# A change to a kernel

A Trainium2 kernel in raw Bass. Each change is traced through the code before it is run; then its result is given, and at the end why.

## The inputs

From the reference program:

~~~python
kernel_name = 'mk_lm_tower_d1_tok_ids256_r4_71a524'
~~~

The reference program's inputs, by name, type and shape:

~~~text
x: int32 [32, 512]
mask_BS_i0_1: int32 [32, 512]
itok_BS_0_299: int32 [32, 512]
L0_tok_skill_w: float32 [21]
L0_tok_skill_b: float32 [21]
L0_tok_att_w: float32 [21]
L0_tok_att_b: float32 [21]
L0_tok_mast_w: float32 [22]
L0_tok_mast_b: float32 [22]
L0_tok_proj_w: float32 [64, 64]
L0_tok_proj_b: float32 [64]
L0_attn_E: float32 [64, 256]
L0_attn_Dx: float32 [256, 64]
L0_attn_Dy: float32 [256, 64]
L0_ffn_gamma: float32 [64]
L0_ffn_beta: float32 [64]
L0_ffn_Wr: float32 [64, 8]
L0_ffn_br: float32 [8]
L0_ffn_W1: float32 [8, 64, 128]
L0_ffn_b1: float32 [8, 128]
L0_ffn_W2: float32 [8, 128, 64]
L0_ffn_b2: float32 [8, 64]
~~~

## The kernel

This version passes the check below. Parts that the changes do not touch are left out, as marked.

~~~python
from contextlib import ExitStack
import numpy as np
import concourse.bass as bass
from concourse import mybir
F32 = mybir.dt.float32
F16 = mybir.dt.float16
BF16 = mybir.dt.bfloat16
I32 = mybir.dt.int32
U32 = mybir.dt.uint32
ALU = mybir.AluOpType
ACT = mybir.ActivationFunctionType
AX_X = mybir.AxisListType.X
P = 128
B, S = 32, 512
C = S // P
J = B * C
D = 64
NS = 256
NK = NS // P
E = 8
HID = 128
NP = E // 2
SKILLS = 75
D3 = 21
NF = 4
PIECES = 3
KF = NF * PIECES * PIECES
DECAY = 0.97
# ... lines 29 to 31 left out
OFF = [0, 512, 896, 1152]
WIDE = [S - P * sc for sc in range(C)]
CAUSAL = OFF[-1] + WIDE[-1]
GROUP = 8
NG = J // GROUP
# ... lines 37 to 41 left out
    def __init__(self, eng, sem, base=0):
        self.eng, self.sem, self.base, self.n = eng, sem, base, 0
# ... lines 44 to 48 left out
def wait(eng, sem, value):
    if not isinstance(value, int) or value > 0:
        eng.wait_ge(sem, value)
def program(nc, x, r, skill_w, skill_b, att_w, att_b, mast_w, mast_b, proj_w, proj_b, Ea, Dx, Dy, gamma, beta,
            Wr, br, W1, b1, W2, b2, ident, masks, decays, out):
    with ExitStack() as ctx:
        def sb(name, shape, dt=F32):
            return ctx.enter_context(nc.sbuf_tensor(name, shape, dt))
        def sem(name):
            return ctx.enter_context(nc.semaphore(name))
        def scratch(name, shape, dt):
# ... lines 60 to 68 stand in the diff
        ident_f, mask_sb = sb("ident_f", [P, P]), sb("mask_sb", [P, 2 * P])
        causal_f = mask_sb[:, P:2 * P]
        ident_h, ident_b = sb("ident_h", [P, P], F16), sb("ident_b", [P, P], BF16)
        upto_b = sb("upto_b", [P, P], BF16)
        dec = sb("dec", [P, 2 * C + E])
        fold_f = sb("fold_f", [P, D])
        skill_T, right_T = sb("skill_T", [P, J]), sb("right_T", [P, J])
        skill_row = sb("skill_row", [J, P], BF16)
        right_parts = sb("right_parts", [P, J, 4], BF16)
# ... lines 78 to 105 left out
        attempts = sb("attempts", [P, J])
        valid, feat_t = sb("valid", [P, J]), sb("feat_t", [P, J])
        feat = sb("feat", [P, NF, J])
        feat_r = sb("feat_r", [P, NF, J])
        stat_h0 = sb("stat_h0", [P, J, 6])
# ... lines 111 to 120 stand in the diff
        def over(array, at, *shape):
# ... lines 122 to 131 stand in the diff
        st_a, t_a = sb("st_a", [P, C, 6]), sb("t_a", [P, 4, C])
        an = sb("an", [P, C, D])
        a_p, aT = sb("a_p", [P, C, 2 * D], F16), sb("aT", [P, S], F16)
        ys = over(parts_flat, 4 * S, NK, S)
# ... lines 136 to 140 left out
        xc, xc_t = sb("xc", [P, C, D]), sb("xc_t", [P, C, D])
        x_p, xT = sb("x_p", [P, C, 2 * D], F16), sb("xT", [P, S], F16)
        lg, top, top_i = sb("lg", [P, C, E]), sb("top", [P, C, E]), sb("top_i", [P, C, E], U32)
# ... lines 144 to 159 stand in the diff
        pe_tok_T, pe_wT, pe_bias = sem("pe_tok_T"), sem("pe_wT"), sem("pe_bias")
        projT_in, pe_tab, tab_c_in, pe_tabT, tabT_in, pe_g, table_ready = (
            sem("projT_in"), sem("pe_tab"), sem("tab_c_in"), sem("pe_tabT"), sem("tabT_in"), sem("pe_g"),
            sem("table_ready"))
        parts_in, pe_parts, weights_in = sem("parts_in"), sem("pe_parts"), sem("weights_in")
        dve_set = sem("dve_set")
        tok_in = sem("tok_in")
        same_in, pe_counts = sem("same_in"), sem("pe_counts")
# ... lines 168 to 185 stand in the diff
        pool_steps = sem("pool_steps")
        dv_passed = sem("dv_passed")
        po_in, po_ub, po_al, po_xt, po_xc = sem("po_in"), sem("po_ub"), sem("po_al"), sem("po_xt"), sem("po_xc")
# ... lines 189 to 191 left out
        n_bank, h_bank = [mA, mB], [hA, hB]
        tp_h = tp[:, :].bitcast(F16)
        ly_lg = ly[:, 0:C * PIECES * E]
        ly_w = ly[:, 256:512].bitcast(F16)
# ... lines 196 to 201 stand in the diff
        def h_of(b):
            return h_all[:, bass.ds(b * C * D, C * D)].rearrange("p (c d) -> p c d", c=C)
        block = ctx.enter_context(nc.Block())
        @block.sync
        def _(sp):
            sp.dma_start(xi[:], x.rearrange("b (c p) -> (b c) p", p=P)).then_inc(ld_x, 16)
            sp.dma_start(ri[:], r.rearrange("b (c p) -> (b c) p", p=P)).then_inc(ld_x, 16)
            sp.dma_start(ident_f[:], ident).then_inc(ld_c, 16)
            sp.dma_start(mask_sb[:], masks).then_inc(ld_c, 16)
            sp.dma_start(dec[:], decays).then_inc(ld_c, 16)
            sp.dma_start(proj_sb[:], proj_w).then_inc(ld_w, 16)
            sp.dma_start(projb[:], proj_b.unsqueeze(0)).then_inc(ld_w, 16)
            sp.wait_ge(zeroed, 1)
            sp.dma_start(s4[0:D3, 0:1], skill_w.unsqueeze(1)).then_inc(ld_w, 16)
            sp.dma_start(s4[D3:2 * D3, 1:2], att_w.unsqueeze(1)).then_inc(ld_w, 16)
            sp.dma_start(s4[2 * D3:D, 2:3], mast_w.unsqueeze(1)).then_inc(ld_w, 16)
            sp.dma_start(s4[0:D3, 3:4], skill_b.unsqueeze(1)).then_inc(ld_w, 16)
            sp.dma_start(s4[D3:2 * D3, 3:4], att_b.unsqueeze(1)).then_inc(ld_w, 16)
            sp.dma_start(s4[2 * D3:D, 3:4], mast_b.unsqueeze(1)).then_inc(ld_w, 16)
            sp.dma_start(dx_sb[:], Dx.rearrange("(k p) d -> p k d", p=P)).then_inc(ld_w, 16)
            sp.wait_ge(rows_ready, 1)
            sp.dma_start(skill_row_d, skill_row[:]).then_inc(st_rows, 16)
            sp.wait_ge(st_rows, 16)
# ... lines 225 to 231 stand in the diff
            sp.wait_ge(st_table, 16)
            sp.wait_ge(table_zeroed, 1)
            for g in range(PIECES):
                for piece in range(PIECES):
# ... lines 236 to 252 stand in the diff
            for b in range(4):
                load_factor(b)
            with sp.Fori(3, B - 1) as i:
# ... lines 256 to 259 left out
            sp.wait_ge(st_out, 16 * B)
        @block.gpsimd
        def _(pool):
# ... lines 263 to 270 left out
            pool.dma_start(wr_sb[0:D, :], Wr).then_inc(ld_w2, 16)
            pool.dma_start(wr_sb[D:P, :], Wr).then_inc(ld_w2, 16)
# ... lines 273 to 278 stand in the diff
            pool.affine_select(out=low, in_=low, compare_op=ALU.is_ge, fill=0.0, base=0,
                               pattern=[[-2, NP], [-1, 2], [0, D]], channel_multiplier=1).then_inc(pool_steps, 1)
            pool.wait_ge(pool_steps, 2)
            for n, d in enumerate(list(range(1, E)) + list(range(E + 1, 2 * E))):
                pool.affine_select(out=low, in_=low, compare_op=ALU.not_equal, fill=0.0, base=-d,
                                   pattern=[[-2, NP], [-1, 2], [0, D]], channel_multiplier=1).then_inc(pool_steps, 1)
                pool.wait_ge(pool_steps, 3 + n)
            pool.memset(power[:], -0.5).then_inc(pool_steps, 1)
            pool.wait_ge(pool_steps, 2 * E + 1)
# ... lines 288 to 294 stand in the diff
                    .then_inc(po_in, 1)
            def weighted_input(b):
                wait(pool, pe_a, b)
                pool.wait_ge(po_in, b + 1)
                pool.tensor_tensor(ub[:], ub_t[:], wide(u_scale[:, bass.ds(b * C, C)], D), ALU.mult).then_inc(po_ub, 1)
            def attn_low(b):
                pool.wait_ge(ac_ah, b + 1)
                pool.tensor_tensor(a_p[:, :, D:2 * D], an[:], a_p[:, :, 0:D], ALU.subtract).then_inc(po_al, 1)
# ... lines 303 to 305 left out
            def centred(b):
                pool.wait_ge(dv_h, b + 1)
                wait(pool, po_xc, b)
                pool.tensor_tensor(h_scale[:], t_h[:, 2, :], power[:], ALU.pow).then_inc(po_h_scale, 1)
                pool.tensor_tensor(xc_t[:], h_of(b), wide(h_mean[:], D), ALU.subtract).then_inc(po_xt, 1)
                wait(pool, po_xl, b)
# ... lines 312 to 314 left out
            def centred_low(b):
                pool.wait_ge(ac_xh, b + 1)
                pool.tensor_tensor(x_p[:, :, D:2 * D], xc[:], x_p[:, :, 0:D], ALU.subtract).then_inc(po_xl, 1)
            def add_pairs(b, n):
                pool.wait_ge(dv_tm, NP * b + 2 * n + 2)
                wait(pool, po_acc, b)
                pool.tensor_tensor(half[:, n, :], tm[:, 2 * n, :], tm[:, 2 * n + 1, :], ALU.add).then_inc(po_half, 1)
            def add_halves(b):
                pool.wait_ge(po_half, 2 * b + 2)
                wait(pool, pe_fold, b)
                pool.tensor_tensor(acc[:], half[:, 0, :], half[:, 1, :], ALU.add).then_inc(po_acc, 1)
# ... lines 326 to 351 left out
            turn(B - 1, True, True, True, True, False)
            turn(B, False, True, True, True, False)
            turn(B + 1, False, False, True, True, False)
            add_pairs(B - 1, 1)
# ... lines 356 to 382 stand in the diff
                act.activation(pm[:, OFF[sc] + P:OFF[sc] + WIDE[sc]], n_bank[sc % 2][:, P:WIDE[sc]], ACT.Copy)\
                   .then_inc(ac_off, 1)
            def attn_high(b):
                act.wait_ge(dv_an, b + 1)
                wait(act, pe_aT, b)
                act.activation(a_p[:, :, 0:D], an[:], ACT.Copy).then_inc(ac_ah, 1)
            def attn_T(b):
                act.wait_ge(pe_aT, b + 1)
                wait(act, pe_y, NK * b)
                act.activation(aT[:], ly_w[:, :], ACT.Copy).then_inc(ac_aT, 1)
            def centred_high(b):
                act.wait_ge(po_xc, b + 1)
                wait(act, pe_xT, b)
                act.activation(x_p[:, :, 0:D], xc[:], ACT.Copy).then_inc(ac_xh, 1)
            def centred_T(b):
                act.wait_ge(pe_xT, b + 1)
                wait(act, pe_hid, E * b)
                wait(act, pe_lg, b)
                act.activation(xT[:], tp_h[:, 0:S], ACT.Copy).then_inc(ac_xT, 1)
            def gelu(b, e):
                act.wait_ge(pe_hid, E * b + e + 1)
                wait(act, pe_zz, NP * b)
                act.activation(hid[:, e, :], h_bank[e % 2][:, :], ACT.Gelu, bias=b1T[:, e:e + 1],
                               scale=w1_scale[:, e:e + 1]).then_inc(ac_gelu, 1)
            def tanh(b):
                act.wait_ge(dv_gap, b + 1)
                act.activation(tanh_g[:], gap[:], ACT.Tanh, scale=0.5).then_inc(ac_tanh, 1)
            def weights_T(b):
                act.wait_ge(pe_wT2, b + 1)
                wait(act, pe_wb, NP * b)
                act.activation(wT[:], ly_w[0:2 * E, :], ACT.Copy).then_inc(ac_wT, 1)
            def weights_wide(b, q):
                act.wait_ge(pe_wb, NP * b + q + 1)
                wait(act, dv_tm, NP * b - NP + q + 1)
                act.activation(wb[:, q, :], tp[:, :], ACT.Copy).then_inc(ac_wb, 1)
            def z_copy(b):
                act.wait_ge(pe_z, b + 1)
                wait(act, dv_h, b)
                act.activation(z_sb[:], az_z, ACT.Copy).then_inc(ac_z, 1)
            def turn(i, att, res, mlp, done, ahead):
# ... lines 423 to 448 left out
                if att:
                    attn_T(i)
                if mlp:
                    gelu(k, 6)
# ... lines 453 to 465 stand in the diff
            turn(2, True, True, True, False, True)
            with act.Fori(3, B - 1) as i:
                turn(i, True, True, True, True, True)
            turn(B - 1, True, True, True, True, False)
# ... lines 470 to 472 left out
        def _(dve):
            s = Steps(dve, dve_set)
            def op(instruction):
                s.done(instruction)
                s.last()
# ... lines 478 to 501 left out
            dve.tensor_scalar(skill_row[:], xf[:], float(SKILLS), -1.0, ALU.min, ALU.max).then_inc(rows_ready, 1)
            dve.wait_ge(ld_c, 48)
            dve.tensor_copy(ident_h[:], ident_f[:]).then_inc(ids_ready, 1)
            dve.tensor_copy(ident_b[:], ident_f[:]).then_inc(ids_ready, 1)
            op(dve.tensor_copy(upto_b[:], mask_sb[:, 0:P]))
            op(dve.tensor_copy(fold_f[0:D, :], ident_f[0:D, 0:D]))
# ... lines 508 to 514 stand in the diff
            op(dve.tensor_copy(right_T[:], bank[1][:, P:2 * P]))
            op(dve.memset(right_parts[:], 1.0))
            op(dve.tensor_copy(right_parts[:, :, 1], right_T[:]))
# ... lines 518 to 569 stand in the diff
            dve.wait_ge(pe_tab, 1)
            op(dve.tensor_copy(table[:, 0:D], bank[3][0:NF, 0:D]))
            op(dve.tensor_reduce(table_m[:], table[:, 0:D], AX_X, ALU.add))
            op(dve.tensor_scalar(table_m[:], table_m[:], 1.0 / D, None, ALU.mult))
            dve.tensor_scalar(table_c[:], table[:, 0:D], table_m[:, 0:1], None, ALU.subtract).then_inc(tab_c_in, 1)
            dve.wait_ge(pe_tabT, 1)
            dve.tensor_copy(table_cT[:], bank[3][0:D, D:D + NF]).then_inc(tabT_in, 1)
# ... lines 577 to 586 left out
            dve.tensor_scalar(bet_wide[:], bet_wide[:], bet[:, 0:1], None, ALU.add).then_inc(wide_beta, 1)
# ... lines 588 to 619 left out
            op(dve.tensor_tensor(eT[:], eT[:], wide(e_mean[:], D), ALU.subtract))
            op(dve.tensor_tensor(eT[:], eT[:], wide(dy_scale[:, 0:NK], D), ALU.mult))
            dve.wait_ge(pe_parts, 1)
# ... lines 623 to 647 stand in the diff
            s.last()
            op(dve.tensor_scalar(feat_t[:], var_h0[:], EPS, None, ALU.add))
            rsqrt(rstd[:], feat_t[:], newton[:], s)
# ... lines 651 to 665 stand in the diff
            op(dve.tensor_tensor_scan(row_any, row_nz, row_one, 0.0, ALU.max, ALU.add))
            op(dve.tensor_copy(row_one[:, 3:S], row_any[:, 0:S - 3]))
            op(dve.tensor_tensor(row_w, row_w, row_one, ALU.max))
            op(dve.tensor_scalar(row_one, row_one, -grow, grow, ALU.mult, ALU.add))
            op(dve.tensor_tensor_scan(row_any, row_one, row_w, 0.0, ALU.mult, ALU.add))
            op(dve.memset(row_d, 0.0))
            op(dve.tensor_scalar(row_d[:, 1:S], row_any[:, 0:S - 1], 1.0, DECAY, ALU.min, ALU.mult))
# ... lines 673 to 696 stand in the diff
                wait(dve, pe_a, b)
                dve.tensor_tensor(pm[:, OFF[sc]:OFF[sc] + P], n_bank[sc % 2][:, 0:P], causal_f, ALU.mult)\
                   .then_inc(dv_diag, 1)
            def finish(b):
                dve.wait_ge(pe_fold, b + 1)
                wait(dve, st_out, 16 * b)
# ... lines 703 to 707 left out
            def attn_scale(b, s):
# ... lines 709 to 722 left out
                wait(dve, po_al, b)
# ... lines 724 to 727 left out
            def gate(b, k):
                dve.wait_ge(pe_y, NK * b + k + 1)
                wait(dve, pe_z, b)
# ... lines 731 to 745 left out
            def z_var(b, s):
                s.last()
                dve.tensor_tensor(t_z[:, 2, :], t_z[:, 0, :], t_z[:, 1, :], ALU.add).then_inc(dv_var_z, 1)
# ... lines 749 to 780 left out
            def largest(b, s):
                s.last()
                dve.nop().then_inc(dv_passed, 1)
                for c in range(C):
                    s.done(dve.max(top[:, c, :], lg[:, c, :]))
            def which(b, s):
                s.last()
                dve.tensor_tensor(gap[:], top[:, :, 0], top[:, :, 1], ALU.subtract).then_inc(dv_gap, 1)
# ... lines 789 to 807 left out
            def weight_high(b, s):
                s.last()
                wait(dve, pe_wT2, b)
                s.done(dve.tensor_copy(w_p[:, :, 0:E], pick[:, 0]))
            def weight_low(b, s):
                s.last()
                dve.tensor_tensor(w_p[:, :, E:2 * E], pick[:, 0], w_p[:, :, 0:E], ALU.subtract).then_inc(dv_w, 1)
            def weigh(b, q):
                dve.wait_ge(pe_zz, NP * b + q + 1)
                dve.wait_ge(ac_wb, NP * b + q + 1)
                wait(dve, po_acc, b)
                dve.scalar_tensor_tensor(tm[:, q, :], zb[:, :], b2_pair[:, q:q + 1], wb[:, q, :], ALU.add, ALU.mult)\
                   .then_inc(dv_tm, 1)
            def turn(i, att, res, mlp, done, ahead):
# ... lines 822 to 831 left out
                if att:
                    diagonal(i, 0)
                    diagonal(i, 1)
                if mlp:
                    softmax(k, m)
                if res:
# ... lines 838 to 859 stand in the diff
                    attn_scale(i, a)
                if done:
# ... lines 862 to 886 left out
        def _(pe):
            pe.wait_ge(ld_c, 48)
            pe.wait_ge(ints_f, 2)
            pe.transpose(bank[1][:, 0:P], xf[:], ident_f[:])
            pe.transpose(bank[1][:, P:2 * P], rf[:], ident_f[:]).then_inc(pe_tok_T, 1)
            pe.wait_ge(ld_w, 16 * 9)
            pe.transpose(bank[2][0:D, 0:D], proj_sb[:], ident_f[0:D, 0:D])
# ... lines 894 to 914 stand in the diff
            pe.transpose(bank[3][0:D, D:D + NF], table_c[:], ident_f[0:NF, 0:NF]).then_inc(pe_tabT, 1)
            pe.wait_ge(tabT_in, 1)
            pe.matmul(bank[3][0:NF, P:P + NS], table_cT[:], dxT[:], start=True, stop=True).then_inc(pe_g, 1)
# ... lines 918 to 931 left out
            for part in range(2):
# ... lines 933 to 935 left out
                for k in range(NK):
                    at = (part * NK + k) * P
# ... lines 938 to 996 stand in the diff
                if sc >= 2:
                    pe.wait_ge(dv_diag, C * b + sc - 1)
                    pe.wait_ge(ac_off, (C - 1) * b + sc - 1)
                for k in range(NK):
# ... lines 1001 to 1003 left out
            def values(b):
                pe.wait_ge(dv_diag, C * (b + 1))
                pe.wait_ge(ac_off, (C - 1) * (b + 1))
                pe.wait_ge(po_ub, b + 1)
                wait(pe, ac_z, b)
                for tc in range(C):
                    for sc in range(tc + 1):
                        at = OFF[sc] + P * (tc - sc)
# ... lines 1012 to 1014 left out
            def attn_T(b):
                pe.wait_ge(po_al, b + 1)
                pe.wait_ge(ac_ah, b + 1)
                wait(pe, ac_wT, b - 1)
                wait(pe, dv_out, b - 2)
# ... lines 1020 to 1022 left out
            def y_core(b):
                pe.wait_ge(ac_aT, b + 1)
# ... lines 1025 to 1028 left out
            def z_out(b):
                pe.wait_ge(dv_y, NK * (b + 1))
# ... lines 1031 to 1035 left out
            def centred_T(b):
                pe.wait_ge(po_xl, b + 1)
                wait(pe, ac_wb, NP * b)
# ... lines 1039 to 1041 left out
            def logits(b, att):
                pe.wait_ge(ac_xT, b + 1)
                if att:
                    pe.wait_ge(ac_aT, b + 2)
# ... lines 1046 to 1075 left out
            def fold(b):
                pe.wait_ge(po_acc, b + 1)
                if isinstance(b, int):
                    pe.wait_ge(ac_wT, min(b + 2, B))
# ... lines 1080 to 1085 left out
            def turn(i, att, res, mlp, done, ahead):
# ... lines 1087 to 1130 left out
                    centred_T(r)
                if mlp:
                    expert_out(k, 3)
# ... lines 1134 to 1139 stand in the diff
            turn(2, True, True, True, False, True)
            with pe.Fori(3, B - 1) as i:
# ... lines 1142 to 1149 left out
def constants():
    row, col = np.arange(P)[:, None], np.arange(P)[None, :]
# ... lines 1152 to 1171 left out
~~~

## The check

Each version is built for the chip and then run in the instruction-level simulator with its race detector on. The run must end, and the outputs must be finite and agree with the reference within bounds. A version can fail by a data race, a semaphore race, a deadlock, NaN or inf, wrong values, a read of memory that it has not written, or a refusal by the build. The simulator fills memory that was never written with NaN and refuses most reads of bytes that still belong to an earlier tile. The race detector takes semaphore waits and drains, with what follows from them, as order. Queue order serves between TensorE's matmuls and transposes, except in the row-tile case below; on another engine it does not order a compute instruction's write after an earlier compute instruction's read, whatever the distance. It also counts as data races, when nothing orders them, two engines on one PSUM bank and 32-partition quadrant, reads included; two matmuls from different row tiles of one tiling mode into one bank and quadrant; and two Pool instructions in which different Q7 cores both read or both write the same 16 partitions, the cores being counted from each operand's start partition. A wait on an engine's compute instruction covers its earlier compute instructions. Most reads of SBUF or PSUM bytes last written under another tensor's name are refused, padding included.

## Change 1, to the kernel above

~~~diff
--- before.py
+++ after.py
@@ -60,9 +60,8 @@
             return nc.dram_tensor(name, shape, dt, kind="Internal").ap()
         bank = [ctx.enter_context(nc.psum_tensor(f"bank{n}", [P, 512], F32)) for n in range(8)]
         skill_row_d = scratch("skill_row_d", (J, P), BF16)
-        upd_sum_d = scratch("upd_sum_d", (J, P), F32)
-        recip_d = scratch("recip_d", (B, S), F32)
-        factor_d = scratch("factor_d", (B, S), F32)
+        upd_d = scratch("upd_d", (J, 2, P), F32)
+        factor_d = scratch("factor_d", (B, 2, S), F32)
         table_d = scratch("table_d", (NF, PIECES, D + NS), BF16)
         xi, ri = sb("xi", [J, P], I32), sb("ri", [J, P], I32)
         xf, rf = sb("xf", [J, P]), sb("rf", [J, P])
@@ -111,10 +110,10 @@
         mean_h0, var_h0 = sb("mean_h0", [P, J]), sb("var_h0", [P, J])
         rstd, u_scale = sb("rstd", [P, J]), sb("u_scale", [P, J])
         newton = sb("newton", [P, J])
-        upd_sum, recip_T = sb("upd_sum", [P, J]), sb("recip_T", [P, J])
-        upd_sum_T, recip_j = sb("upd_sum_T", [J, P]), sb("recip_j", [J, P])
+        stat_g = sb("stat_g", [P, 2, GROUP, 6])
+        upd_sum, upd_T = sb("upd_sum", [P, J]), sb("upd_T", [J, 2, P])
         h_all = sb("h_all", [P, J * D])
-        rows_or_scaled = sb("rows_or_scaled", [P, J * P], BF16)
+        skill_rows = sb("skill_rows", [P, J * P], BF16)
         feat_parts = sb("feat_parts", [P, J, P], BF16)
         feat_k = sb("feat_k", [P, J * P], BF16)
         same = sb("same", [P, 2, CAUSAL], BF16)
@@ -122,10 +121,10 @@
             n = int(np.prod(shape))
             flat = array.bitcast(F32)[:, at:at + n]
             return flat.rearrange("p (a b) -> p a b", a=shape[0]) if len(shape) == 2 else flat
-        row_u, row_w, row_nz, row_any, row_one, row_d = [over(feat_k[0:B, :], n * S, S) for n in range(6)]
+        row_u, row_w, row_nz, row_any, row_one, row_d, row_rstd = [over(skill_rows[0:B, :], n * S, S) for n in range(7)]
         parts_flat = feat_parts[:].rearrange("p j n -> p (j n)")
         relu_b = over(parts_flat, 0, NK, S)
-        factor = sb("factor", [P, S])
+        factor = sb("factor", [P, 2, S])
         xs = over(parts_flat, 2 * S, NK, S)
         pm = over(parts_flat, 9 * S, CAUSAL)
         ub, ub_t = sb("ub", [P, C, D]), sb("ub_t", [P, C, D])
@@ -144,16 +143,16 @@
         gap, tanh_g, wgt = sb("gap", [P, C]), sb("tanh_g", [P, C]), sb("wgt", [P, 2, C])
         pick = sb("pick", [P, 2, C, E])
         w_p, wT = sb("w_p", [P, C, 2 * E], F16), sb("wT", [2 * E, S], F16)
-        wb = over(feat_k[:], E * S, NP, S)
-        hid = over(feat_k[:], 0, E, S)
-        tm = over(feat_k[:], (E + NP) * S, NP, S)
+        wb = over(skill_rows[:], E * S, NP, S)
+        hid = over(skill_rows[:], 0, E, S)
+        tm = over(skill_rows[:], (E + NP) * S, NP, S)
         half, acc = over(parts_flat, 6 * S, 2, S), over(parts_flat, 8 * S, S)
         o_sb = sb("o_sb", [P, C, D])
         ld_x, ld_c, ld_w, ld_w2 = sem("ld_x"), sem("ld_c"), sem("ld_w"), sem("ld_w2")
         ld_rows = [sem(f"ld_rows{n}") for n in range(4)]
-        ld_table, ld_row_u, ld_recip, ld_factor = sem("ld_table"), sem("ld_row_u"), sem("ld_recip"), sem("ld_factor")
-        st_rows, st_table, st_upd, st_recip, st_out = (sem("st_rows"), sem("st_table"), sem("st_upd"),
-                                                       sem("st_recip"), sem("st_out"))
+        ld_table, ld_row_u, ld_factor = sem("ld_table"), sem("ld_row_u"), sem("ld_factor")
+        st_rows, st_table, st_upd, st_factor, st_out = (sem("st_rows"), sem("st_table"), sem("st_upd"),
+                                                        sem("st_factor"), sem("st_out"))
         zeroed, table_zeroed = sem("zeroed"), sem("table_zeroed")
         ints_f, rows_ready, sel_ready = sem("ints_f"), sem("rows_ready"), sem("sel_ready")
         ids_ready, gammas_in, wide_beta = sem("ids_ready"), sem("gammas_in"), sem("wide_beta")
@@ -168,18 +167,18 @@
         feats_in, pe_featT, featT_in = sem("feats_in"), sem("pe_featT"), sem("featT_in")
         pe_h0, pe_g2 = sem("pe_h0"), sem("pe_g2")
         h0_in, sum_a, sum_v, h0_stats = sem("h0_in"), sem("sum_a"), sem("sum_v"), sem("h0_stats")
-        upd_in, pe_updT, updT_in, pe_recT = sem("upd_in"), sem("pe_updT"), sem("updT_in"), sem("pe_recT")
-        scalars_in, recip_ready = sem("scalars_in"), sem("recip_ready")
-        scaled_in, pe_scT, scT_in = sem("scaled_in"), sem("pe_scT"), sem("scT_in")
+        h0_bn, parts_zeroed = sem("h0_bn"), sem("parts_zeroed")
+        upd_in, pe_updT, updT_in = sem("upd_in"), sem("pe_updT"), sem("updT_in")
+        factors_in, scales_in = sem("factors_in"), sem("scales_in")
         pe_pre, pe_s, pe_a, pe_aT, pe_y, pe_z = (sem("pe_pre"), sem("pe_s"), sem("pe_a"), sem("pe_aT"), sem("pe_y"),
                                                  sem("pe_z"))
         pe_xT, pe_lg, pe_hid, pe_zz, pe_wT2, pe_wb, pe_fold = (
             sem("pe_xT"), sem("pe_lg"), sem("pe_hid"), sem("pe_zz"), sem("pe_wT2"), sem("pe_wb"), sem("pe_fold"))
-        ac_relu, ac_off, ac_ah, ac_aT, ac_xh, ac_xT = (sem("ac_relu"), sem("ac_off"), sem("ac_ah"), sem("ac_aT"),
-                                                       sem("ac_xh"), sem("ac_xT"))
+        ac_off, ac_ah, ac_aT, ac_xh, ac_xT = sem("ac_off"), sem("ac_ah"), sem("ac_aT"), sem("ac_xh"), sem("ac_xT")
         ac_gelu, ac_tanh, ac_wT, ac_wb = sem("ac_gelu"), sem("ac_tanh"), sem("ac_wT"), sem("ac_wb")
         ac_z = sem("ac_z")
         dv_x, dv_diag, dv_an, dv_y, dv_h = sem("dv_x"), sem("dv_diag"), sem("dv_an"), sem("dv_y"), sem("dv_h")
+        dv_relu = sem("dv_relu")
         dv_gap, dv_w, dv_tm, dv_out, dv_lg = sem("dv_gap"), sem("dv_w"), sem("dv_tm"), sem("dv_out"), sem("dv_lg")
         dv_var_z = sem("dv_var_z")
         att_steps, res_steps, mlp_steps = sem("att_steps"), sem("res_steps"), sem("mlp_steps")
@@ -196,6 +195,7 @@
         ly_y = ly[:, 256:512]
         az_a = az[:, 0:C * D].rearrange("p (c d) -> p c d", c=C)
         az_z = az[:, C * D:2 * C * D].rearrange("p (c d) -> p c d", c=C)
+        feat_bank, h0_bank = [bank[0], bank[6]], [bank[1], bank[7]]
         counts = bank[0][:, :].rearrange("p (j k) -> p j k", k=4)
         def wide(ap, n):
             return ap.unsqueeze(2).to_broadcast([ap.shape[0], ap.shape[1], n])
@@ -225,7 +225,7 @@
             rows = skill_row_d.rearrange("j p -> (j p)").unsqueeze(0)
             n = J * P // 4
             for q in range(4):
-                sp.dma_start(rows_or_scaled[:, q * n:(q + 1) * n],
+                sp.dma_start(skill_rows[:, q * n:(q + 1) * n],
                              rows[:, q * n:(q + 1) * n].to_broadcast([P, n])).then_inc(ld_rows[q], 16)
             sp.wait_ge(table_ready, 1)
             sp.dma_start(table_d, table_p[:]).then_inc(st_table, 16)
@@ -236,17 +236,20 @@
                     row = NF * (PIECES * g + piece)
                     sp.dma_start(table_k[row:row + NF, :], table_d[:, g, :]).then_inc(ld_table, 16)
             sp.wait_ge(updT_in, 1)
-            sp.dma_start(upd_sum_d, upd_sum_T[:]).then_inc(st_upd, 16)
+            sp.dma_start(upd_d, upd_T[:]).then_inc(st_upd, 16)
             sp.wait_ge(st_upd, 16)
-            sp.dma_start(row_u, upd_sum_d.rearrange("(b c) p -> b (c p)", c=C)).then_inc(ld_row_u, 16)
-            sp.wait_ge(scalars_in, 1)
-            sp.dma_start(recip_d, row_w).then_inc(st_recip, 16)
-            sp.dma_start(factor_d, row_nz).then_inc(st_recip, 16)
-            sp.wait_ge(st_recip, 32)
-            sp.dma_start(recip_j[:], recip_d.rearrange("b (c p) -> (b c) p", p=P)).then_inc(ld_recip, 16)
+            for n, row in enumerate((row_u, row_rstd)):
+                sp.dma_start(row.rearrange("b (c p) -> b c p", p=P),
+                             upd_d[:, n, :].rearrange("(b c) p -> b c p", c=C)).then_inc(ld_row_u, 16)
+            sp.wait_ge(factors_in, 1)
+            sp.dma_start(factor_d[:, 0, :], row_nz).then_inc(st_factor, 16)
+            sp.dma_start(factor_d[:, 1, :], row_w).then_inc(st_factor, 16)
+            sp.wait_ge(st_factor, 32)
             def load_factor(b):
                 wait(sp, dv_x, 2 * b)
-                sp.dma_start(factor[:], factor_d[bass.ds(b, 1), :].to_broadcast([P, S])).then_inc(ld_factor, 16)
+                row = factor_d[bass.ds(b, 1)].rearrange("o two t -> o (two t)")
+                sp.dma_start(factor[:].rearrange("p two t -> p (two t)"), row.to_broadcast([P, 2 * S]))\
+                  .then_inc(ld_factor, 16)
             def store(b):
                 sp.wait_ge(dv_out, b + 1)
                 sp.dma_start(out[bass.ds(b, 1)].rearrange("o (c p) d -> p (o c) d", p=P), o_sb[:]).then_inc(st_out, 16)
@@ -273,6 +276,7 @@
             pool.dma_start(br_sb[:], br.unsqueeze(0).to_broadcast([P, E])).then_inc(ld_w2, 16)
             pool.dma_start(w2_sb[:], W2.rearrange("e h d -> h e d")).then_inc(ld_w2, 16)
             pool.dma_start(b2_sb[:], b2.rearrange("(q two) d -> q (two d)", two=2)).then_inc(ld_w2, 16)
+            pool.memset(feat_parts[:].rearrange("p j n -> p (j n)").bitcast(U32), 0).then_inc(parts_zeroed, 1)
             pool.memset(sel[:], 1.0).then_inc(pool_steps, 1)
             pool.wait_ge(pool_steps, 1)
             low = sel[:, :, :].rearrange("k q (two m) -> k q two m", two=2)
@@ -288,7 +292,7 @@
             pool.nop().then_inc(sel_ready, 1)
             def centred_input(b):
                 if isinstance(b, int) and b == 0:
-                    pool.wait_ge(scaled_in, 1)
+                    pool.wait_ge(scales_in, 1)
                     pool.wait_ge(h0_in, NG)
                 wait(pool, po_ub, b)
                 pool.tensor_tensor(ub_t[:], h_of(b), wide(mean_h0[:, bass.ds(b * C, C)], D), ALU.subtract)\
@@ -356,27 +360,21 @@
             add_halves(B - 1)
         @block.scalar
         def _(act):
-            def group(g):
+            act.wait_ge(ld_c, 48)
+            act.activation(tanh_g[:], dec[:, 0:C], ACT.Gelu)
+            def group(g, side):
                 act.wait_ge(pe_h0, g + 1)
-                act.activation(h_all[:, bass.ds(g * GROUP * D, GROUP * D)], bank[1][:, :], ACT.Copy)\
+                act.activation(h_all[:, bass.ds(g * GROUP * D, GROUP * D)], h0_bank[side][:, :], ACT.Copy)\
                    .then_inc(h0_in, 1)
-                for n in range(0, GROUP // 2, 2):
+                for n in range(GROUP // 2 - 1):
                     act.wait_ge(pe_g2, (GROUP // 2) * g + n + 1)
                     for k in range(2):
                         pre = bank[2 + n][:, k * NS:(k + 1) * NS]
                         act.activation(pre, pre, ACT.Relu,
                                        accum_out=upd_sum[:, bass.ds(g * GROUP + 2 * n + k, 1)]).then_inc(sum_a, 1)
-            with act.Fori(0, NG) as g:
-                group(g)
-            with act.Fori(0, NG // 2) as g:
-                act.wait_ge(pe_scT, 2 * g + 1)
-                act.activation(rows_or_scaled[:, bass.ds(g * 2 * GROUP * P, GROUP * P)], bank[0][:, :].bitcast(BF16),
-                               ACT.Copy).then_inc(scT_in, 1)
-            def relu(b):
-                wait(act, dv_x, NK * b)
-                for k in range(NK):
-                    act.wait_ge(pe_pre, NK * b + k + 1)
-                    act.activation(relu_b[:, k, :], n_bank[k][:, :], ACT.Relu).then_inc(ac_relu, 1)
+            with act.Fori(0, NG // 2) as pair:
+                group(2 * pair, 0)
+                group(2 * pair + 1, 1)
             def off_diagonal(b, sc):
                 act.wait_ge(dv_diag, C * b + sc + 1)
                 wait(act, pe_a, b)
@@ -453,13 +451,10 @@
                     weights_wide(k, 2)
                     gelu(k, 7)
                     weights_wide(k, 3)
-                if ahead:
-                    relu(i + 1)
                 if res:
                     centred_T(r)
                 if att:
                     z_copy(i)
-            relu(0)
             act.wait_ge(weights_in, 1)
             turn(0, True, False, False, False, True)
             turn(1, True, True, False, False, True)
@@ -508,7 +503,6 @@
             op(dve.tensor_copy(fold_f[D:P, :], ident_f[D:P, D:P]))
             op(dve.memset(ones_row[:], 0.0))
             dve.memset(ones_row[:, NF - 1:NF], 1.0).then_inc(ids_ready, 1)
-            dve.memset(feat_parts[:].rearrange("p j n -> p (j n)").bitcast(U32), 0).then_inc(ids_ready, 1)
             dve.memset(table_k[:], 0.0).then_inc(table_zeroed, 1)
             dve.wait_ge(pe_tok_T, 1)
             op(dve.tensor_copy(skill_T[:], bank[1][:, 0:P]))
@@ -518,52 +512,6 @@
             op(dve.tensor_tensor(feat_t[:], right_T[:], right_parts[:, :, 1], ALU.subtract))
             op(dve.tensor_copy(right_parts[:, :, 2], feat_t[:]))
             dve.tensor_tensor(right_parts[:, :, 3], feat_t[:], right_parts[:, :, 2], ALU.subtract).then_inc(tok_in, 1)
-            def equal(b, side):
-                wait(dve, pe_counts, b - 1)
-                for sc in range(C):
-                    row = bass.ds(b * S + sc * P, P)
-                    mine = skill_T[:, bass.ds(b * C + sc, 1)]
-                    last = dve.scalar_tensor_tensor(same[:, side, OFF[sc]:OFF[sc] + P], rows_or_scaled[:, row], mine,
-                                                    upto_b[:], ALU.is_equal, ALU.mult)
-                    if sc < C - 1:
-                        rest = bass.ds(b * S + (sc + 1) * P, WIDE[sc] - P)
-                        last.then_inc(same_in, 1)
-                        last = dve.tensor_scalar(same[:, side, OFF[sc] + P:OFF[sc] + WIDE[sc]],
-                                                 rows_or_scaled[:, rest], mine, None, ALU.is_equal)
-                    last.then_inc(same_in, 1)
-            for q in range(4):
-                dve.wait_ge(ld_rows[q], 16)
-                n = B // 8
-                if q == 0:
-                    equal(0, 0)
-                    equal(1, 1)
-                with dve.Fori(max(1, n * q), n * (q + 1)) as pair:
-                    equal(2 * pair, 0)
-                    equal(2 * pair + 1, 1)
-            op(dve.tensor_scalar(valid[:], skill_T[:], 0.0, None, ALU.is_ge))
-            op(dve.scalar_tensor_tensor(valid[:], skill_T[:], float(SKILLS), valid[:], ALU.is_lt, ALU.mult))
-            dve.wait_ge(pe_counts, B)
-            op(dve.tensor_copy(attempts[:], counts[:, :, 0]))
-            op(dve.tensor_scalar(feat_t[:], attempts[:], 1.0, None, ALU.max))
-            op(dve.reciprocal(feat_t[:], feat_t[:]))
-            op(dve.tensor_reduce(newton[:], counts[:, :, 1:4], AX_X, ALU.add))
-            op(dve.tensor_tensor(feat_t[:], feat_t[:], newton[:], ALU.mult))
-            op(dve.tensor_tensor(feat[:, 0, :], skill_T[:], valid[:], ALU.mult))
-            op(dve.tensor_tensor(feat[:, 1, :], attempts[:], valid[:], ALU.mult))
-            op(dve.tensor_tensor(feat[:, 2, :], feat_t[:], valid[:], ALU.mult))
-            op(dve.tensor_copy(feat[:, 3, :], valid[:]))
-            def cut(source):
-                for piece in range(PIECES):
-                    at = feat_parts[:, :, NF * piece:NF * (piece + 1)].rearrange("p j f -> p f j")
-                    op(dve.tensor_copy(at, source))
-                    if piece < PIECES - 1:
-                        op(dve.tensor_tensor(feat_r[:], source, at, ALU.subtract))
-                        source = feat_r[:]
-                n = NF * PIECES
-                op(dve.tensor_copy(feat_parts[:, :, n:2 * n], feat_parts[:, :, 0:n]))
-                op(dve.tensor_copy(feat_parts[:, :, 2 * n:3 * n], feat_parts[:, :, 0:n]))
-            cut(feat[:])
-            dve.nop().then_inc(feats_in, 1)
             dve.wait_ge(pe_wT, 1)
             dve.tensor_copy(projT[:], bank[2][0:D, 0:D]).then_inc(projT_in, 1)
             op(dve.tensor_copy(dxT[:], bank[2][0:D, D:D + NS]))
@@ -623,25 +571,86 @@
             op(dve.tensor_copy(w1k[:, 0].rearrange("p e h -> p (e h)"), bank[2][:, :].bitcast(F16)))
             op(dve.tensor_copy(w1k[:, 1].rearrange("p e h -> p (e h)"), bank[3][:, :].bitcast(F16)))
             dve.tensor_copy(dyT[:].rearrange("p k n -> p (k n)"), bank[4][:, 0:NS].bitcast(F16)).then_inc(weights_in, 1)
-            def group(g):
+            def equal(b, side):
+                wait(dve, pe_counts, b - 1)
+                for sc in range(C):
+                    row = bass.ds(b * S + sc * P, P)
+                    mine = skill_T[:, bass.ds(b * C + sc, 1)]
+                    last = dve.scalar_tensor_tensor(same[:, side, OFF[sc]:OFF[sc] + P], skill_rows[:, row], mine,
+                                                    upto_b[:], ALU.is_equal, ALU.mult)
+                    if sc < C - 1:
+                        rest = bass.ds(b * S + (sc + 1) * P, WIDE[sc] - P)
+                        last.then_inc(same_in, 1)
+                        last = dve.tensor_scalar(same[:, side, OFF[sc] + P:OFF[sc] + WIDE[sc]],
+                                                 skill_rows[:, rest], mine, None, ALU.is_equal)
+                    last.then_inc(same_in, 1)
+            for q in range(4):
+                dve.wait_ge(ld_rows[q], 16)
+                n = B // 8
+                if q == 0:
+                    equal(0, 0)
+                    equal(1, 1)
+                with dve.Fori(max(1, n * q), n * (q + 1)) as pair:
+                    equal(2 * pair, 0)
+                    equal(2 * pair + 1, 1)
+            op(dve.tensor_scalar(valid[:], skill_T[:], 0.0, None, ALU.is_ge))
+            op(dve.scalar_tensor_tensor(valid[:], skill_T[:], float(SKILLS), valid[:], ALU.is_lt, ALU.mult))
+            dve.wait_ge(pe_counts, B)
+            op(dve.tensor_copy(attempts[:], counts[:, :, 0]))
+            op(dve.tensor_scalar(feat_t[:], attempts[:], 1.0, None, ALU.max))
+            op(dve.reciprocal(feat_t[:], feat_t[:]))
+            op(dve.tensor_reduce(newton[:], counts[:, :, 1:4], AX_X, ALU.add))
+            op(dve.tensor_tensor(feat_t[:], feat_t[:], newton[:], ALU.mult))
+            op(dve.tensor_tensor(feat[:, 0, :], skill_T[:], valid[:], ALU.mult))
+            op(dve.tensor_tensor(feat[:, 1, :], attempts[:], valid[:], ALU.mult))
+            op(dve.tensor_tensor(feat[:, 2, :], feat_t[:], valid[:], ALU.mult))
+            op(dve.tensor_copy(feat[:, 3, :], valid[:]))
+            def cut(source):
+                for piece in range(PIECES):
+                    at = feat_parts[:, :, NF * piece:NF * (piece + 1)].rearrange("p j f -> p f j")
+                    op(dve.tensor_copy(at, source))
+                    if piece < PIECES - 1:
+                        op(dve.tensor_tensor(feat_r[:], source, at, ALU.subtract))
+                        source = feat_r[:]
+                n = NF * PIECES
+                op(dve.tensor_copy(feat_parts[:, :, n:2 * n], feat_parts[:, :, 0:n]))
+                op(dve.tensor_copy(feat_parts[:, :, 2 * n:3 * n], feat_parts[:, :, 0:n]))
+            dve.wait_ge(parts_zeroed, 1)
+            cut(feat[:])
+            dve.nop().then_inc(feats_in, 1)
+            def features(g, side):
                 dve.wait_ge(pe_featT, g + 1)
-                dve.tensor_copy(feat_k[:, bass.ds(g * GROUP * P, GROUP * P)], bank[0][:, :].bitcast(BF16))\
+                dve.tensor_copy(feat_k[:, bass.ds(g * GROUP * P, GROUP * P)], feat_bank[side][:, :].bitcast(BF16))\
                    .then_inc(featT_in, 1)
+            def group(g, side):
                 dve.wait_ge(h0_in, g + 1)
+                wait(dve, h0_stats, g - 1)
                 for n in range(GROUP):
-                    at = stat_h0[:, bass.ds(g * GROUP + n, 1), :].rearrange("p o k -> p (o k)")
-                    dve.bn_stats(at, h_all[:, bass.ds((g * GROUP + n) * D, D)]).then_inc(h0_stats, 1)
-                for n in range(1, GROUP // 2, 2):
-                    dve.wait_ge(pe_g2, (GROUP // 2) * g + n + 1)
-                    for k in range(2):
-                        pre = bank[2 + n][:, k * NS:(k + 1) * NS]
-                        dve.tensor_scalar(pre, pre, 0.0, None, ALU.max, ALU.add,
-                                          accum_out=upd_sum[:, bass.ds(g * GROUP + 2 * n + k, 1)]).then_inc(sum_v, 1)
-            with dve.Fori(0, NG) as g:
-                group(g)
-            dve.wait_ge(h0_stats, J)
-            dve.wait_ge(sum_v, J // 2)
-            dve.wait_ge(sum_a, J // 2)
+                    dve.bn_stats(stat_g[:, side, n, :], h0_bank[side][:, n * D:(n + 1) * D]).then_inc(h0_bn, 1)
+                dve.wait_ge(pe_g2, (GROUP // 2) * (g + 1))
+                for k in range(2):
+                    at = g * GROUP + GROUP - 2 + k
+                    pre = bank[5][:, k * NS:(k + 1) * NS]
+                    dve.tensor_scalar(pre, pre, 0.0, None, ALU.max, ALU.add,
+                                      accum_out=upd_sum[:, bass.ds(at, 1)]).then_inc(sum_v, 1)
+                dve.wait_ge(h0_bn, GROUP * (g + 1))
+                dve.tensor_copy(stat_h0[:, bass.ds(g * GROUP, GROUP), :], stat_g[:, side]).then_inc(h0_stats, 1)
+            features(0, 0)
+            features(1, 1)
+            group(0, 0)
+            features(2, 0)
+            group(1, 1)
+            with dve.Fori(1, NG // 2 - 1) as pair:
+                features(2 * pair + 1, 1)
+                group(2 * pair, 0)
+                features(2 * pair + 2, 0)
+                group(2 * pair + 1, 1)
+            features(NG - 1, 1)
+            group(NG - 2, 0)
+            group(NG - 1, 1)
+            dve.wait_ge(h0_stats, NG)
+            dve.wait_ge(sum_v, 2 * NG)
+            dve.wait_ge(sum_a, (GROUP - 2) * NG)
             mean(stat_h0, mean_h0[:], feat_t[:], s)
             s.last()
             variance(stat_h0, var_h0[:], feat_t[:], s)
@@ -651,15 +660,16 @@
             s.last()
             dve.tensor_tensor(upd_sum[:], upd_sum[:], rstd[:], ALU.mult).then_inc(upd_in, 1)
             op(dve.tensor_scalar(feat_t[:], var_h0[:], 1.0 + EPS, EPS * EPS, ALU.mult, ALU.add))
+            dve.wait_ge(pe_updT, 1)
+            dve.tensor_copy(upd_T[:].rearrange("j two p -> j (two p)"), bank[1][:, 0:2 * P]).then_inc(updT_in, 1)
             rsqrt(u_scale[:], feat_t[:], newton[:], s)
             s.last()
             op(dve.tensor_tensor(u_scale[:].rearrange("p (b c) -> p b c", c=C),
                                  u_scale[:].rearrange("p (b c) -> p b c", c=C),
                                  dec[:, 0:C].unsqueeze(1).to_broadcast([P, B, C]), ALU.mult))
-            dve.wait_ge(pe_updT, 1)
-            dve.tensor_copy(upd_sum_T[:], bank[1][:, 0:P]).then_inc(updT_in, 1)
+            dve.nop().then_inc(scales_in, 1)
             grow = DECAY / L1_EPS
-            dve.wait_ge(ld_row_u, 16)
+            dve.wait_ge(ld_row_u, 32)
             op(dve.tensor_scalar(row_w, row_u, 1.0 / L1_EPS, 1.0, ALU.mult, ALU.min))
             op(dve.tensor_scalar(row_nz, row_u, 0.0, None, ALU.is_gt))
             op(dve.memset(row_one, 0.0))
@@ -673,24 +683,19 @@
             op(dve.tensor_tensor(row_d, row_d, row_u, ALU.add))
             op(dve.tensor_scalar(row_d, row_d, L1_EPS, None, ALU.max))
             op(dve.reciprocal(row_w, row_d))
-            dve.tensor_scalar(row_nz, row_w, DECAY, None, ALU.mult).then_inc(scalars_in, 1)
-            dve.wait_ge(pe_recT, 1)
-            op(dve.tensor_tensor(recip_T[:], rstd[:], bank[1][:, P:2 * P], ALU.mult))
-            for f in range(NF):
-                op(dve.tensor_tensor(feat[:, f, :], feat[:, f, :], recip_T[:], ALU.mult))
-            cut(feat[:])
-            dve.nop().then_inc(scaled_in, 1)
-            with dve.Fori(0, NG // 2) as g:
-                dve.wait_ge(pe_scT, 2 * g + 2)
-                dve.tensor_copy(rows_or_scaled[:, bass.ds((2 * g + 1) * GROUP * P, GROUP * P)],
-                                bank[1][:, :].bitcast(BF16)).then_inc(scT_in, 1)
+            op(dve.tensor_scalar(row_nz, row_w, DECAY, None, ALU.mult))
+            dve.tensor_tensor(row_w, row_w, row_rstd, ALU.mult).then_inc(factors_in, 1)
             def scan(b):
                 dve.wait_ge(ld_factor, 16 * (b + 1))
                 wait(dve, pe_s, C * b)
                 wait(dve, dv_y, NK * b)
                 for k in range(NK):
-                    dve.wait_ge(ac_relu, NK * b + k + 1)
-                    dve.tensor_tensor_scan(xs[:, k, :], factor[:], relu_b[:, k, :], 0.0, ALU.mult, ALU.add)\
+                    dve.wait_ge(pe_pre, NK * b + k + 1)
+                    dve.scalar_tensor_tensor(relu_b[:, k, :], n_bank[k][:, :], 0.0, factor[:, 1, :], ALU.max, ALU.mult)\
+                       .then_inc(dv_relu, 1)
+                for k in range(NK):
+                    dve.wait_ge(dv_relu, NK * b + k + 1)
+                    dve.tensor_tensor_scan(xs[:, k, :], factor[:, 0, :], relu_b[:, k, :], 0.0, ALU.mult, ALU.add)\
                        .then_inc(dv_x, 1)
             def diagonal(b, sc):
                 dve.wait_ge(pe_s, C * b + sc + 1)
@@ -838,22 +843,22 @@
                     residual(r, n)
                 if mlp:
                     place(k, m)
+                if att:
+                    diagonal(i, 2)
                 if res:
                     h_stats(r, n)
                 if mlp:
                     merge(k, m)
+                if att:
+                    diagonal(i, 3)
                 if res:
                     h_halves(r, n)
-                if att:
-                    diagonal(i, 2)
                 if mlp:
                     weight_high(k, m)
                 if res:
                     h_parts(r, n)
                 if mlp:
                     weight_low(k, m)
-                if att:
-                    diagonal(i, 3)
                 if res:
                     h_var(r, n)
                 if att:
@@ -894,21 +899,8 @@
             for k in range(NK):
                 last = pe.transpose(bank[2][0:D, D + k * P:D + (k + 1) * P], dx_sb[:, k, :], ident_f[:])
             last.then_inc(pe_wT, 1)
-            def count(b, side):
-                pe.wait_ge(same_in, (2 * C - 1) * (b + 1))
-                for tc in range(C):
-                    for sc in range(tc + 1):
-                        at = OFF[sc] + P * (tc - sc)
-                        last = pe.matmul(bank[0][:, bass.ds((b * C + tc) * 4, 4)], same[:, side, at:at + P],
-                                         right_parts[:, bass.ds(b * C + sc, 1), :].rearrange("p o k -> p (o k)"),
-                                         start=(sc == 0), stop=(sc == tc))
-                last.then_inc(pe_counts, 1)
-            pe.wait_ge(tok_in, 1)
-            with pe.Fori(0, B // 2) as pair:
-                count(2 * pair, 0)
-                count(2 * pair + 1, 1)
             pe.wait_ge(projT_in, 1)
-            pe.wait_ge(ids_ready, 4)
+            pe.wait_ge(ids_ready, 3)
             pe.matmul(bank[3][0:NF, 0:D], s4[:], projT[:], start=True, stop=False)
             pe.matmul(bank[3][0:NF, 0:D], ones_row[:], projb[:], start=False, stop=True).then_inc(pe_tab, 1)
             pe.wait_ge(tab_c_in, 1)
@@ -938,59 +930,68 @@
                     last = pe.transpose(bank[4][:, :].bitcast(F16)[:, at:at + P],
                                         dy_p[:, part, k].rearrange("n u d -> n (u d)"), ident_h[:])
             last.then_inc(pe_parts, 1)
-            def group(g, first):
-                if first:
-                    pe.wait_ge(feats_in, 1)
-                    pe.wait_ge(weights_in, 1)
+            def count(b, side):
+                pe.wait_ge(same_in, (2 * C - 1) * (b + 1))
+                for tc in range(C):
+                    for sc in range(tc + 1):
+                        at = OFF[sc] + P * (tc - sc)
+                        last = pe.matmul(bank[0][:, bass.ds((b * C + tc) * 4, 4)], same[:, side, at:at + P],
+                                         right_parts[:, bass.ds(b * C + sc, 1), :].rearrange("p o k -> p (o k)"),
+                                         start=(sc == 0), stop=(sc == tc))
+                last.then_inc(pe_counts, 1)
+            pe.wait_ge(tok_in, 1)
+            with pe.Fori(0, B // 2) as pair:
+                count(2 * pair, 0)
+                count(2 * pair + 1, 1)
+            def features(g, side):
+                wait(pe, featT_in, g - 1)
                 for n in range(GROUP):
-                    last = pe.transpose(bank[0][:, :].bitcast(BF16)[:, n * P:(n + 1) * P],
+                    last = pe.transpose(feat_bank[side][:, :].bitcast(BF16)[:, n * P:(n + 1) * P],
                                         feat_parts[:, bass.ds(g * GROUP + n, 1), :].rearrange("p o k -> p (o k)"),
                                         ident_b[:])
                 last.then_inc(pe_featT, 1)
+            def group(g, side):
                 pe.wait_ge(featT_in, g + 1)
-                if first:
-                    pe.wait_ge(ld_table, 16 * PIECES * PIECES)
-                else:
-                    pe.wait_ge(h0_in, g)
+                wait(pe, h0_bn, GROUP * (g - 1))
                 for n in range(GROUP):
-                    last = pe.matmul(bank[1][:, n * D:(n + 1) * D], feat_k[:, bass.ds((g * GROUP + n) * P, P)],
+                    last = pe.matmul(h0_bank[side][:, n * D:(n + 1) * D], feat_k[:, bass.ds((g * GROUP + n) * P, P)],
                                      table_k[:, 0:D], start=True, stop=True)
                 last.then_inc(pe_h0, 1)
                 for n in range(GROUP // 2):
-                    if not first:
-                        pe.wait_ge([sum_a, sum_v][n % 2], (GROUP // 2) * (g - 1) + 2 * (n // 2) + 2)
+                    if n < GROUP // 2 - 1:
+                        wait(pe, sum_a, (GROUP - 2) * g + (2 * n + 2 - (GROUP - 2)) if not isinstance(g, int) or g
+                             else 0)
+                    else:
+                        wait(pe, sum_v, 2 * g)
                     for k in range(2):
                         last = pe.matmul(bank[2 + n][:, k * NS:(k + 1) * NS],
                                          feat_k[:, bass.ds((g * GROUP + 2 * n + k) * P, P)],
                                          table_k[:, D:D + NS], start=True, stop=True)
                     last.then_inc(pe_g2, 1)
-            group(0, True)
-            with pe.Fori(1, NG) as g:
-                group(g, False)
+            pe.wait_ge(feats_in, 1)
+            pe.wait_ge(weights_in, 1)
+            pe.wait_ge(ld_table, 16 * PIECES * PIECES)
+            features(0, 0)
+            features(1, 1)
+            group(0, 0)
+            features(2, 0)
+            group(1, 1)
+            with pe.Fori(1, NG // 2 - 1) as pair:
+                features(2 * pair + 1, 1)
+                group(2 * pair, 0)
+                features(2 * pair + 2, 0)
+                group(2 * pair + 1, 1)
+            features(NG - 1, 1)
+            group(NG - 2, 0)
+            group(NG - 1, 1)
             pe.wait_ge(upd_in, 1)
-            pe.transpose(bank[1][:, 0:P], upd_sum[:], ident_f[:]).then_inc(pe_updT, 1)
-            pe.wait_ge(ld_recip, 16)
-            pe.transpose(bank[1][:, P:2 * P], recip_j[:], ident_f[:]).then_inc(pe_recT, 1)
-            pe.wait_ge(scaled_in, 1)
-            def scaled(g, side, first):
-                if not first:
-                    pe.wait_ge(scT_in, 2 * g)
-                for n in range(GROUP):
-                    last = pe.transpose(bank[side][:, :].bitcast(BF16)[:, n * P:(n + 1) * P],
-                                        feat_parts[:, bass.ds((2 * g + side) * GROUP + n, 1), :]
-                                        .rearrange("p o k -> p (o k)"), ident_b[:])
-                last.then_inc(pe_scT, 1)
-            scaled(0, 0, True)
-            scaled(0, 1, True)
-            with pe.Fori(1, NG // 2) as g:
-                scaled(g, 0, False)
-                scaled(g, 1, False)
-            pe.wait_ge(scT_in, NG)
+            pe.transpose(bank[1][:, 0:P], upd_sum[:], ident_f[:])
+            pe.transpose(bank[1][:, P:2 * P], rstd[:], ident_f[:]).then_inc(pe_updT, 1)
             def update(b):
                 for k in range(NK):
                     wait(pe, dv_y, NK * b + (k + 1 - NK))
                     pe.matmul(n_bank[k][:, :], table_k[:, D + k * P:D + (k + 1) * P],
-                              rows_or_scaled[:, bass.ds(b * S, S)], start=True, stop=True).then_inc(pe_pre, 1)
+                              feat_k[:, bass.ds(b * S, S)], start=True, stop=True).then_inc(pe_pre, 1)
             def scores(b, sc):
                 if sc == 0:
                     pe.wait_ge(dv_x, NK * (b + 1))
@@ -1134,6 +1135,7 @@
                 if res:
                     logits(r, att)
             pe.wait_ge(sel_ready, 1)
+            pe.wait_ge(updT_in, 1)
             update(0)
             turn(0, True, False, False, False, True)
             turn(1, True, True, False, False, True)
~~~

### Trace

1. Hunks in order.
   - DRAM scratch: `upd_d` (J,2,P) and `factor_d` (B,2,S) replace three buffers.
   - SBUF: `stat_g`, `upd_T` and `skill_rows` are new names. `recip_T` and `recip_j` go. The `row_*` views (now seven), `wb`, `hid` and `tm` move onto `skill_rows`. `factor` doubles.
   - Semaphores: `h0_bn`, `parts_zeroed`, `factors_in`, `scales_in`, `st_factor` and `dv_relu` come. `ac_relu`, `scT_in` and others go.
   - `feat_bank` = banks 0, 6; `h0_bank` = banks 1, 7.
   - SP: new `upd_d`, `row_rstd` and `factor_d` traffic.
   - Pool: takes over the `feat_parts` memset and waits `scales_in`.
   - ACT: an early Gelu into `tanh_g`; three of four sum banks; relu removed.
   - DVE: counting moves after weight preparation; `features`/`group` are pipelined; `scan` does its own relu; diagonals 2 and 3 move up.
   - PE: counting moves; groups are pipelined; `update` reads `feat_k`.

2. Views on `skill_rows`. A row holds 128·128·2 = 32768 bytes. Seven rows of 512 floats take 14336. `hid` takes 0–16384, `wb` to 24576, `tm` to 32768, so all fit under one name. Could DMA into `row_u` overwrite bytes `equal` still reads? No, SP waits `updT_in`, an increment on a DVE compute instruction after every `equal`, and a wait on an engine's compute instruction covers its earlier compute instructions. Could `hid` overwrite `row_nz` while SP reads it? `gelu` hangs on `pe_hid`, behind `ac_xT`, behind `dv_x`, behind `ld_factor`, issued after `sp.wait_ge(st_factor, 32)`. Closed.

3. `feat_k` is no longer overlaid, which it needs since `update(b)` reads `feat_k[:, bass.ds(b * S, S)]` to the last batch. PE's last group waits `featT_in` 16, so all 16 groups are written.

4. Zeroing moved to Pool. Who orders the memset before `cut`? `dve.wait_ge(parts_zeroed, 1)`, and PE follows through `feats_in`. `ids_ready` loses one of four increments, and the PE wait drops to 3: `ident_h`, `ident_b`, `ones_row`. The count agrees. The new memset signals `parts_zeroed`, so `pool_steps` counts stand.

5. Counting after weight preparation. Can it deadlock? PE preparation waits on DVE preparation and DMA, none printed on `same_in`. DVE preparation waits `pe_wT`, `pe_tab`, `pe_tabT`, `pe_parts`, all now ahead of `count` on PE. SP's table loads need `table_ready` from DVE and `table_zeroed`. No cycle in printed lines. `features(0, 0)` overwrites bank 0 after `feats_in`, past the DVE reads of `counts`.

6. PE pipeline, NG = 16. Order is F0 F1 G0 F2 G1, then for pair 1..6 F(2p+1) G(2p) F(2p+2) G(2p+1), then F15 G14 G15. Each index occurs once, and DVE has the same order.
   - F2 reuses bank 0 and waits `featT_in` 1: group 0 copied. F3 waits 2 for bank 6. F15 waits 14: group 13 copied.
   - G2 reuses bank 1 with `h0_bn` 8, group 0's statistics. G14 waits 104 = 8·13, through group 12.
   - ACT also reads that bank, and PE no longer waits `h0_in`. DVE waits `h0_in` g+1 before `bn_stats`, so `h0_bn` carries ACT's read too. It also keeps ACT and DVE apart in the bank.
   - `sum_a` for G1: 2, 4, 6, matching group 0's three banks. For G14, n = 0: 84 − 4 = 80 = 78 + 2. `sum_v` for G1 is 2, for bank 5.
   - G0's conditional gives 0, which `wait` skips.

7. DVE side. `stat_g[:, side]` is rewritten two groups later; does queue order serve? It would not, but `wait(dve, h0_stats, g - 1)` proves the copy of g−2 finished. The copy waits `h0_bn` 8(g+1). Totals: `h0_stats` 16, `sum_v` 32, `sum_a` 6·16 = 96; all match. `upd_sum` columns 0–5 come from ACT and 6–7 from DVE. `bn_stats` has a single PSUM input.

8. Deadlock in the pipeline? DVE `features(2)` needs F2, ahead of G1 on PE. G1 needs `sum_a`/`sum_v` of group 0, which ACT and DVE reach without G1. The pattern repeats in the loop.

9. ACT's first Gelu has no increment, and `tanh` later writes the same `tanh_g`. DVE waits later ACT increments (`sum_a`) before `dv_gap`, which `tanh` waits, so the chain covers it. `dec` is complete at `ld_c` 48.

10. Transposes into bank 1 follow `upd_in`, which follows `sum_a` 96, so group 14's readers are done. `pe_updT` sits on the second transpose, and the Trainium skill's TensorE page says matmuls complete in program order. The copy is [128, 256] into `upd_T`. Both `row` DMAs land before `ld_row_u` 32, the full total. PE's new `wait_ge(updT_in, 1)` protects bank 1 before `update(0)`; the other banks were drained before `upd_in`.

11. Values. The old path scaled features by rstd·recip before the matmul, then applied relu. The new one multiplies relu by `factor[:, 1]` = `row_w` · `row_rstd`; the scale is positive, so they agree. `factor[:, 0]` is `row_nz`, as before. `row_nz` is computed under `op` before `row_w` is rewritten in place.

12. `scan`. Does `relu_b` of b overwrite what scan b−1 reads? `wait(dve, pe_s, C * b)` follows PE's `wait_ge(dv_x, NK * (b + 1))` in `scores(b-1, 0)`, so those scans finished. Scores overwrite `n_bank` after `dv_x`, hence after the DVE relu reads. `scalar_tensor_tensor` has one PSUM input, legal under the PSUM page. `load_factor(b)` waits `dv_x` 2b, which covers both factor halves. For b = 0 the bytes belong to `feat_parts`; PE's transposes of it precede `pe_pre`.

13. Pool's earlier start: `scales_in` follows an `op` on `u_scale`, whose closing wait makes it complete; `mean_h0` was finished earlier, and `h0_in` NG covers `h_all`.

14. Diagonals moved up. `diagonal(i, 2)` needs `scores(i, 2)`, which needs diagonal 0 and the first off-diagonal. Diagonal 3 now precedes `weight_high` and `weight_low`. A cycle would need PE or ACT to place these scores or off-diagonals behind `dv_w` or a residual result. The PE and ACT turn bodies are left out, so this cannot be settled; no printed line makes such an edge.

15. Space: +3456 bytes, −1536, about 1.9 KiB net; the total cannot be formed.

16. No fault follows from the printed lines. The riskiest new access is PE rewriting an `h0_bank` that ACT and DVE both read; `wait(pe, h0_bn, GROUP * (g - 1))`, with `h0_in` ahead of it on DVE, closes it. The residual doubt is the diagonal order against unseen turn bodies. The forecast is a pass.

Verdict before the run: it passes the check (chance of passing: 83 in 100).

### Result

The version passed the check.

## Why change 1 passed

A near version failed with a data race:

~~~text
PsumBankConflict: PSUM bank conflict (core 0): DVE READ(bank1) and the earlier PE WRITE(bank1) both use PSUM bank 1, partitions 0-31, and nothing orders them: the earlier instruction is PE instruction #758 and engine DVE is only synchronized with PE instructions through #756.
Prior Instruction I-3272 :  PE Matmult out=[dt.float32@bank1_set:[[512, 128], [1, 512]]] in=[dt.bfloat16@feat_k_set:[[16384, 128], [1, 512]], dt.bfloat16@table_k_set+192:[[320, 128], [1, 128]]] start_tensor_calc=True stop_tensor_calc=True tile_size=(128, 128) tile_position=(0, 0)  update:S[pe_pre]++1
[cut]
~~~

From that version to this one:

~~~diff
--- before.py
+++ after.py
@@ -1136,4 +1136,5 @@
                     logits(r, att)
             pe.wait_ge(sel_ready, 1)
+            pe.wait_ge(updT_in, 1)
             update(0)
             turn(0, True, False, False, False, True)
~~~

The easiest place to break is bank 1 at the start of the main loop. PE transposes `upd_sum` and `rstd` into `bank[1][:, 0:2 * P]`, and DVE then copies that region into `upd_T`. `update(0)` soon overwrites whole `n_bank` banks.

The message shows one of these is bank 1: the PE instruction writes `bank1_set`, 512 columns, updates `pe_pre`, and reads `table_k_set+192`. Since D + k·P = 64 + 128 = 192, it is the k = 1 matmul.

At b = 0 the wait on `dv_y` is 2·0 + (k + 1 − 2), so −1 and 0, and `wait` skips both. Without the extra line PE waits only for `upd_in` and `sel_ready`, and neither follows the DVE copy. DVE knows PE through #756, likely the transpose that increments `pe_updT`; the DVE read is likely the `upd_T` copy.

`pe.wait_ge(updT_in, 1)` holds PE until that copy has signalled completion.

Before the change, the removed `pe.wait_ge(scT_in, NG)` stood ahead of `update(0)`. It covered the old `upd_sum_T` copy, which precedes the DVE `scT_in` increments.

The rule comes from the message and the PSUM page: two engines must not meet unordered in one bank and quadrant.

On a chip. No chip run of this version is shown, and a pass in the simulator leaves that open.

The trace in hindsight. The forecast was right. Step 10 decided it: it names `pe.wait_ge(updT_in, 1)` as what "protects bank 1 before `update(0)`", and the near version fails in that bank. Step 16 put the greatest risk at the `h0_bank` rewrite instead; that access is closed by its own line. The recounts hold: `sum_a` 96, `sum_v` 32, `h0_bn` 104 before group 14, `sum_a` 80 there. Step 14 rested on left-out PE and ACT turn bodies; the pass settles for the simulator that moving the diagonals makes no deadlock.

To carry over. When a change removes a preparation stage, list the waits that went with it and check which of them also kept the next writer of a PSUM bank behind its last reader on another engine, especially where the first loop trip skips its own wait.
